# Reordering of output matmuls, routing transposes, logits and placement on the tensor and scalar engines at the end of the first attention block

A Trainium2 kernel in raw Bass for eight cores, reviewed for correctness before it was run.

## The reference

~~~python
import numpy as np
import jax
import jax.numpy as jnp
def _softmax(x, axis=-1):
    return jax.nn.softmax(x, axis=axis)
def _gelu(x):
    return jax.nn.gelu(x, approximate=True)
def _silu(x):
    return jax.nn.silu(x)
def _sigmoid(x):
    return jax.nn.sigmoid(x)
def _layernorm(x, axis=-1, eps=1e-5):
    m = jnp.mean(x, axis=axis, keepdims=True)
    v = jnp.var(x, axis=axis, keepdims=True)
    return (x - m) / jnp.sqrt(v + eps)
def _scatter_add(tgt, idx, src, axis=0):
    return tgt.at[idx].add(src)
def _segment_sum(src, seg, n):
    return jax.ops.segment_sum(src, seg, n)
kernel_name = 'mk_hybrid_d1_jaxref_1024_26705f'
def setup_inputs(seed: int = 0):
    np.random.seed(seed)
    _w = jnp.asarray
    def _L0_attn_a_setup():
        import jax, jax.numpy as jnp
        import numpy as np
        B, L, D = (8, 4096, 1024)
        LN_EPS = 1e-05
        def _linear_attn(q, k, v):
            d = q.shape[-1]
            q = jax.nn.softmax(q, axis=-1) * d ** (-0.5)
            k = jax.nn.softmax(k, axis=-2)
            context = jnp.einsum('bld,ble->bde', k, v)
            return jnp.einsum('bld,bde->ble', q, context)
        def _layernorm(x, gamma, beta):
            mu = jnp.mean(x, axis=-1, keepdims=True)
            var = jnp.var(x, axis=-1, keepdims=True)
            return (x - mu) * jax.lax.rsqrt(var + LN_EPS) * gamma + beta
        key = jax.random.key(seed)
        ks = jax.random.split(key, 5)
        scale = 1.0 / np.sqrt(D)
        return {'x': jax.random.normal(ks[0], (B, L, D), dtype=jnp.float32), 'Wq': jax.random.normal(ks[1], (D, D), dtype=jnp.float32) * scale, 'Wk': jax.random.normal(ks[2], (D, D), dtype=jnp.float32) * scale, 'Wv': jax.random.normal(ks[3], (D, D), dtype=jnp.float32) * scale, 'Wo': jax.random.normal(ks[4], (D, D), dtype=jnp.float32) * scale, 'bo': jnp.zeros((D,), dtype=jnp.float32), 'gamma': jnp.ones((D,), dtype=jnp.float32), 'beta': jnp.zeros((D,), dtype=jnp.float32)}
    _L0_attn_a_in = _L0_attn_a_setup()
    def _L0_attn_b_setup():
        import jax, jax.numpy as jnp
        import numpy as np
        N_HEAD = 16
        D_MODEL = 1024
        HEAD_DIM = D_MODEL // N_HEAD
        LAMBDA_INIT = 0.8 - 0.6 * float(np.exp(-0.3 * 1))
        def _rms_norm(x):
            eps = jnp.finfo(x.dtype).eps
            return x * jax.lax.rsqrt(jnp.mean(jnp.square(x), axis=-1, keepdims=True) + eps)
        def _rotary_cos_sin(T, dim, base=10000.0):
            inv_freq = 1.0 / base ** (jnp.arange(0, dim, 2, dtype=jnp.float32) / dim)
            freqs = jnp.outer(jnp.arange(T, dtype=jnp.float32), inv_freq)
            return (jnp.cos(freqs), jnp.sin(freqs))
        def _apply_rotary(x, cos, sin):
            d = x.shape[-1] // 2
            c = cos[None, :, None, None, :]
            s = sin[None, :, None, None, :]
            x1, x2 = (x[..., :d], x[..., d:])
            return jnp.concatenate([x1 * c + x2 * s, -x1 * s + x2 * c], axis=-1)
        def _causal_attn(q, k, v, scale):
            T = q.shape[1]
            scores = jnp.einsum('bthd,bshd->bhts', q, k) * scale
            mask = jnp.tril(jnp.ones((T, T), dtype=bool))
            scores = jnp.where(mask, scores, -jnp.inf)
            w = jax.nn.softmax(scores, axis=-1)
            return jnp.einsum('bhts,bshd->bthd', w, v)
        key = jax.random.key(seed)
        ks = jax.random.split(key, 10)
        B, T, D = (1, 2048, D_MODEL)
        std = 0.02
        return {'x': jax.random.normal(ks[0], (B, T, D), jnp.float32), 'Wq': jax.random.normal(ks[1], (D, D), jnp.float32) * std, 'Wk': jax.random.normal(ks[2], (D, D), jnp.float32) * std, 'Wv': jax.random.normal(ks[3], (D, D), jnp.float32) * std, 'Wproj': jax.random.normal(ks[4], (D, D), jnp.float32) * std, 'lambda_q1': jax.random.normal(ks[5], (HEAD_DIM // 2,), jnp.float32) * 0.1, 'lambda_k1': jax.random.normal(ks[6], (HEAD_DIM // 2,), jnp.float32) * 0.1, 'lambda_q2': jax.random.normal(ks[7], (HEAD_DIM // 2,), jnp.float32) * 0.1, 'lambda_k2': jax.random.normal(ks[8], (HEAD_DIM // 2,), jnp.float32) * 0.1}
    _L0_attn_b_in = _L0_attn_b_setup()
    def _L0_ffn_setup():
        import jax, jax.numpy as jnp
        import numpy as np
        D_MODEL = 1024
        HIDDEN = int(4 * D_MODEL * 2 / 3)
        NUM_EXPERTS = 8
        TOP_K = 2
        B, T = (4, 4096)
        key = jax.random.key(seed)
        ks = jax.random.split(key, 10)
        s = 0.02
        return {'x': jax.random.normal(ks[0], (B, T, D_MODEL), dtype=jnp.float32), 'Wr': jax.random.normal(ks[1], (D_MODEL, NUM_EXPERTS), dtype=jnp.float32) * s, 'br': jnp.zeros((NUM_EXPERTS,), dtype=jnp.float32), 'W1': jax.random.normal(ks[2], (NUM_EXPERTS, D_MODEL, HIDDEN), dtype=jnp.float32) * s, 'b1': jnp.zeros((NUM_EXPERTS, HIDDEN), dtype=jnp.float32), 'W2': jax.random.normal(ks[3], (NUM_EXPERTS, D_MODEL, HIDDEN), dtype=jnp.float32) * s, 'b2': jnp.zeros((NUM_EXPERTS, HIDDEN), dtype=jnp.float32), 'W3': jax.random.normal(ks[4], (NUM_EXPERTS, HIDDEN, D_MODEL), dtype=jnp.float32) * s, 'b3': jnp.zeros((NUM_EXPERTS, D_MODEL), dtype=jnp.float32)}
    _L0_ffn_in = _L0_ffn_setup()
    _d = {
        "L0_attn_a_x": _L0_attn_a_in["x"],
        "L0_attn_a_Wq": _L0_attn_a_in["Wq"],
        "L0_attn_a_Wk": _L0_attn_a_in["Wk"],
        "L0_attn_a_Wv": _L0_attn_a_in["Wv"],
        "L0_attn_a_Wo": _L0_attn_a_in["Wo"],
        "L0_attn_a_bo": _L0_attn_a_in["bo"],
        "L0_attn_a_gamma": _L0_attn_a_in["gamma"],
        "L0_attn_a_beta": _L0_attn_a_in["beta"],
        "L0_attn_b_Wq": _L0_attn_b_in["Wq"],
        "L0_attn_b_Wk": _L0_attn_b_in["Wk"],
        "L0_attn_b_Wv": _L0_attn_b_in["Wv"],
        "L0_attn_b_Wproj": _L0_attn_b_in["Wproj"],
        "L0_attn_b_lambda_q1": _L0_attn_b_in["lambda_q1"],
        "L0_attn_b_lambda_k1": _L0_attn_b_in["lambda_k1"],
        "L0_attn_b_lambda_q2": _L0_attn_b_in["lambda_q2"],
        "L0_attn_b_lambda_k2": _L0_attn_b_in["lambda_k2"],
        "L0_ffn_Wr": _L0_ffn_in["Wr"],
        "L0_ffn_br": _L0_ffn_in["br"],
        "L0_ffn_W1": _L0_ffn_in["W1"],
        "L0_ffn_b1": _L0_ffn_in["b1"],
        "L0_ffn_W2": _L0_ffn_in["W2"],
        "L0_ffn_b2": _L0_ffn_in["b2"],
        "L0_ffn_W3": _L0_ffn_in["W3"],
        "L0_ffn_b3": _L0_ffn_in["b3"],
    }
    _x0 = _d["L0_attn_a_x"]
    _d["L0_attn_a_x"] = jax.random.normal(jax.random.fold_in(jax.random.key(seed), 1), (8, 2048, 1024), dtype=_x0.dtype)
    del _x0
    return _d
def reference(L0_attn_a_x, L0_attn_a_Wq, L0_attn_a_Wk, L0_attn_a_Wv, L0_attn_a_Wo, L0_attn_a_bo, L0_attn_a_gamma, L0_attn_a_beta, L0_attn_b_Wq, L0_attn_b_Wk, L0_attn_b_Wv, L0_attn_b_Wproj, L0_attn_b_lambda_q1, L0_attn_b_lambda_k1, L0_attn_b_lambda_q2, L0_attn_b_lambda_k2, L0_ffn_Wr, L0_ffn_br, L0_ffn_W1, L0_ffn_b1, L0_ffn_W2, L0_ffn_b2, L0_ffn_W3, L0_ffn_b3):
    def _L0_attn_a_ref(x, Wq, Wk, Wv, Wo, bo, gamma, beta):
        import jax, jax.numpy as jnp
        import numpy as np
        B, L, D = (8, 4096, 1024)
        LN_EPS = 1e-05
        def _linear_attn(q, k, v):
            d = q.shape[-1]
            q = jax.nn.softmax(q, axis=-1) * d ** (-0.5)
            k = jax.nn.softmax(k, axis=-2)
            context = jnp.einsum('bld,ble->bde', k, v)
            return jnp.einsum('bld,bde->ble', q, context)
        def _layernorm(x, gamma, beta):
            mu = jnp.mean(x, axis=-1, keepdims=True)
            var = jnp.var(x, axis=-1, keepdims=True)
            return (x - mu) * jax.lax.rsqrt(var + LN_EPS) * gamma + beta
        q = jnp.einsum('bld,de->ble', x, Wq)
        k = jnp.einsum('bld,de->ble', x, Wk)
        v = jnp.einsum('bld,de->ble', x, Wv)
        attn = _linear_attn(q, k, v)
        out = jnp.einsum('ble,ed->bld', attn, Wo) + bo
        return _layernorm(x + out, gamma, beta)
    def _L0_attn_b_ref(x, Wq, Wk, Wv, Wproj, lambda_q1, lambda_k1, lambda_q2, lambda_k2):
        import jax, jax.numpy as jnp
        import numpy as np
        N_HEAD = 16
        D_MODEL = 1024
        HEAD_DIM = D_MODEL // N_HEAD
        LAMBDA_INIT = 0.8 - 0.6 * float(np.exp(-0.3 * 1))
        def _rms_norm(x):
            eps = jnp.finfo(x.dtype).eps
            return x * jax.lax.rsqrt(jnp.mean(jnp.square(x), axis=-1, keepdims=True) + eps)
        def _rotary_cos_sin(T, dim, base=10000.0):
            inv_freq = 1.0 / base ** (jnp.arange(0, dim, 2, dtype=jnp.float32) / dim)
            freqs = jnp.outer(jnp.arange(T, dtype=jnp.float32), inv_freq)
            return (jnp.cos(freqs), jnp.sin(freqs))
        def _apply_rotary(x, cos, sin):
            d = x.shape[-1] // 2
            c = cos[None, :, None, None, :]
            s = sin[None, :, None, None, :]
            x1, x2 = (x[..., :d], x[..., d:])
            return jnp.concatenate([x1 * c + x2 * s, -x1 * s + x2 * c], axis=-1)
        def _causal_attn(q, k, v, scale):
            T = q.shape[1]
            scores = jnp.einsum('bthd,bshd->bhts', q, k) * scale
            mask = jnp.tril(jnp.ones((T, T), dtype=bool))
            scores = jnp.where(mask, scores, -jnp.inf)
            w = jax.nn.softmax(scores, axis=-1)
            return jnp.einsum('bhts,bshd->bthd', w, v)
        B, T, D = x.shape
        nh, hd = (N_HEAD, HEAD_DIM)
        q = (x @ Wq.T).reshape(B, T, 2, nh // 2, hd)
        k = (x @ Wk.T).reshape(B, T, 2, nh // 2, hd)
        v = (x @ Wv.T).reshape(B, T, nh // 2, 2 * hd)
        q, k = (_rms_norm(q), _rms_norm(k))
        cos, sin = _rotary_cos_sin(T, hd)
        q, k = (_apply_rotary(q, cos, sin), _apply_rotary(k, cos, sin))
        q1, q2 = (q[:, :, 0], q[:, :, 1])
        k1, k2 = (k[:, :, 0], k[:, :, 1])
        scale = 1.0 / jnp.sqrt(jnp.asarray(hd, x.dtype))
        y1 = _causal_attn(q1, k1, v, scale)
        y2 = _causal_attn(q2, k2, v, scale)
        lambda_1 = jnp.exp(jnp.sum(lambda_q1 * lambda_k1))
        lambda_2 = jnp.exp(jnp.sum(lambda_q2 * lambda_k2))
        lambda_full = lambda_1 - lambda_2 + LAMBDA_INIT
        y = (y1 - lambda_full * y2).reshape(B, T, D)
        return y @ Wproj.T
    def _L0_ffn_ref(x, Wr, br, W1, b1, W2, b2, W3, b3):
        import jax, jax.numpy as jnp
        import numpy as np
        D_MODEL = 1024
        HIDDEN = int(4 * D_MODEL * 2 / 3)
        NUM_EXPERTS = 8
        TOP_K = 2
        B, T = (4, 4096)
        logits = jnp.einsum('btd,de->bte', x, Wr) + br
        top_w, top_idx = jax.lax.top_k(logits, TOP_K)
        top_w = jax.nn.softmax(top_w, axis=-1)
        gate = jnp.sum(jax.nn.one_hot(top_idx, NUM_EXPERTS, dtype=x.dtype) * top_w[..., None], axis=-2)
        out = jnp.zeros_like(x)
        for e in range(NUM_EXPERTS):
            h = (x @ W1[e] + b1[e]) * jax.nn.silu(x @ W2[e] + b2[e])
            out = out + gate[..., e:e + 1] * (h @ W3[e] + b3[e])
        return out
    x = L0_attn_a_x
    x = x + _L0_attn_a_ref(_layernorm(x, axis=-1), L0_attn_a_Wq, L0_attn_a_Wk, L0_attn_a_Wv, L0_attn_a_Wo, L0_attn_a_bo, L0_attn_a_gamma, L0_attn_a_beta)
    x = x + _L0_ffn_ref(_layernorm(x, axis=-1), L0_ffn_Wr, L0_ffn_br, L0_ffn_W1, L0_ffn_b1, L0_ffn_W2, L0_ffn_b2, L0_ffn_W3, L0_ffn_b3)
    x = x + _L0_attn_b_ref(_layernorm(x, axis=-1), L0_attn_b_Wq, L0_attn_b_Wk, L0_attn_b_Wv, L0_attn_b_Wproj, L0_attn_b_lambda_q1, L0_attn_b_lambda_k1, L0_attn_b_lambda_q2, L0_attn_b_lambda_k2)
    x = x + _L0_ffn_ref(_layernorm(x, axis=-1), L0_ffn_Wr, L0_ffn_br, L0_ffn_W1, L0_ffn_b1, L0_ffn_W2, L0_ffn_b2, L0_ffn_W3, L0_ffn_b3)
    return x
~~~

## The kernel before

This version passed the check below.

Parts that the change does not touch are left out, as marked.

~~~python
import numpy as np
import ml_dtypes
import concourse.bass as bass
import concourse.mybir as mybir
from concourse.bass_utils import run_bass_kernel_spmd
F32 = mybir.dt.float32
BF16 = mybir.dt.bfloat16
U32 = mybir.dt.uint32
I32 = mybir.dt.int32
AF = mybir.ActivationFunctionType
ALU = mybir.AluOpType
AX = mybir.AxisListType
T = 2048
D = 1024
NLC = 16
NDK = 8
LT = 512
NLT = 4
H_RAW = 2730
HPAD = 2816
NHK = 22
NEXP = 8
LN_EPS = 1e-5
RMS_EPS = float(np.finfo(np.float32).eps)
LAMBDA_INIT = 0.8 - 0.6 * float(np.exp(-0.3 * 1))
NHEAD = 8
HD = 64
VDE = 129
PBF_COLS = 65536
PF_COLS = 18944
CAP = 560
TAIL = CAP - 512
REM = 42
NST = 5
REG = 2112
UNITS = 33
RING = 24
DUMP = 640
CONSTS = 10
XB = 5
XR = 4
X1 = 5
ZR = 3
GROUPS = ((0, 4), (4, 8), (8, 12), (12, 14), (14, 16))
NG = len(GROUPS)
EARLY = (tuple(range(12)), (0, 1, 2, 3, 4, 5) + tuple(range(12, 24)))
OVER_SEMS = ("o_arrive", "o_go", "o_done", "o_tab", "o_vec", "o_xg", "o_w3", "o_w12", "o_hmm", "o_yg", "o_sc0",
             "o_sc1", "o_sc2", "o_sc3", "o_xmm", "o_xtev", "o_sev", "o_hev", "o_ymm", "o_act", "o_dve")
B_WEIGHTS = ("bWq", "bWk", "bWv", "bWp")
class Lane:
    def __init__(self, eng, own):
        self.e = eng
        self.own = own
        self.n = 0
        self.reg = None
    def flag(self):
        if self.reg is None:
            self.reg = self.e.alloc_register("flag")
        return self.reg
# ... lines 60 to 102 left out
class Kernel:
    def __init__(self):
# ... lines 105 to 107 left out
        self.shared = [nc.alloc_semaphore(f"stage{k}") for k in range(52)]
        self.sems.update((name, nc.alloc_semaphore(name)) for name in OVER_SEMS)
        dt = {}
        dt["x"] = nc.dram_tensor("x", [T, D], F32, kind="ExternalInput").ap()
        for w in ("aWq", "aWk", "aWv", "aWo"):
            dt[w] = nc.dram_tensor(w, [D, D], F32, kind="ExternalInput").ap()
        for v in ("bo_b", "gamma_b", "beta_b"):
            dt[v] = nc.dram_tensor(v, [128, D], F32, kind="ExternalInput").ap()
        for w in B_WEIGHTS:
            dt[w] = nc.dram_tensor(w, [128, NDK * D], F32, kind="ExternalInput").ap()
        dt["lam"] = nc.dram_tensor("lam", [128, 128], F32, kind="ExternalInput").ap()
        dt["Wr"] = nc.dram_tensor("Wr", [D, NEXP], F32, kind="ExternalInput").ap()
        dt["br_b"] = nc.dram_tensor("br_b", [128, NEXP], F32, kind="ExternalInput").ap()
        dt["W12"] = nc.dram_tensor("W12", [NEXP, NHK, 128, 2048], F32, kind="ExternalInput").ap()
        dt["W3"] = nc.dram_tensor("W3", [NEXP, NHK // 2, 128, 2048], F32, kind="ExternalInput").ap()
        dt["b12"] = nc.dram_tensor("b12", [128, 2 * NEXP * NHK], F32, kind="ExternalInput").ap()
        dt["b12e"] = nc.dram_tensor("b12e", [NEXP, 128, 2 * NHK], F32, kind="ExternalInput").ap()
        dt["b3"] = nc.dram_tensor("b3", [128, NEXP * D // 128], F32, kind="ExternalInput").ap()
        dt["b3p"] = nc.dram_tensor("b3p", [3, NEXP, D], BF16, kind="Internal").ap()
        dt["triu"] = nc.dram_tensor("triu", [128, 128], BF16, kind="ExternalInput").ap()
        dt["ones_sq"] = nc.dram_tensor("ones_sq", [128, 128], BF16, kind="ExternalInput").ap()
        dt["ident"] = nc.dram_tensor("ident", [128, 128], BF16, kind="ExternalInput").ap()
        dt["tri8"] = nc.dram_tensor("tri8", [128, 64], F32, kind="ExternalInput").ap()
        dt["ebase"] = nc.dram_tensor("ebase", [128, NEXP], F32, kind="ExternalInput").ap()
        dt["row_init"] = nc.dram_tensor("row_init", [128, 2 * NLC * 4], U32, kind="ExternalInput").ap()
        dt["slot_init"] = nc.dram_tensor("slot_init", [NEXP * REG, 4], U32, kind="ExternalInput").ap()
        dt["zrows"] = nc.dram_tensor("zrows", [DUMP, D], F32, kind="ExternalInput").ap()
        dt["over"] = nc.dram_tensor("over", [NEXP, 3], I32, kind="Internal").ap()
        dt["slots"] = nc.dram_tensor("slots", [NEXP * REG, 4], U32, kind="Internal").ap()
        dt["cos_t"] = nc.dram_tensor("cos_t", [T, HD], F32, kind="ExternalInput").ap()
        dt["sin_t"] = nc.dram_tensor("sin_t", [T, HD], F32, kind="ExternalInput").ap()
        dt["bmask"] = nc.dram_tensor("bmask", [128, 3], F32, kind="ExternalInput").ap()
        dt["tri"] = nc.dram_tensor("tri", [128, 128], BF16, kind="ExternalInput").ap()
        dt["y"] = nc.dram_tensor("y", [T + DUMP, D], F32, kind="ExternalOutput").ap()
        dt["xspill"] = nc.dram_tensor("xspill", [T + DUMP, D], F32, kind="Internal").ap()
        dt["nspill"] = nc.dram_tensor("nspill", [T, D], BF16, kind="Internal").ap()
        self.dt = dt
        self.pbf = nc.alloc_sbuf_tensor("pbf", [128, PBF_COLS], BF16)
        self.pf = nc.alloc_sbuf_tensor("pf", [128, PF_COLS], F32)
        self.stat = nc.alloc_sbuf_tensor("stat", [128, 256], F32)
        self.b12_sb = nc.alloc_sbuf_tensor("b12_sb", [128, 2 * NEXP * NHK], F32)
        self.br_sb = nc.alloc_sbuf_tensor("br_sb", [128, NEXP], F32)
        self.triu = nc.alloc_sbuf_tensor("triu_sb", [128, 128], BF16)
        self.ones_sq = nc.alloc_sbuf_tensor("ones_sq_sb", [128, 128], BF16)
        self.ident = nc.alloc_sbuf_tensor("ident_sb", [128, 128], BF16)
        self.tri8 = nc.alloc_sbuf_tensor("tri8_sb", [128, 64], F32)
        self.ebase = nc.alloc_sbuf_tensor("ebase_sb", [128, NEXP], F32)
        self.wr_bf = nc.alloc_sbuf_tensor("wr_bf", [128, NDK * 8], BF16)
        self.over = nc.alloc_sbuf_tensor("over_sb", [128, NEXP * 3], I32)
        self.anyover = nc.alloc_sbuf_tensor("anyover", [128, 1], I32)
        self.rowsrc = nc.alloc_sbuf_tensor("rowsrc", [128, 2 * NLC * 4], U32)
        self.b3 = nc.alloc_sbuf_tensor("b3_sb", [128, NEXP * D // 128], F32)
        self.b3p = nc.alloc_sbuf_tensor("b3p_sb", [128, 3 * NEXP * D // 128], BF16)
        self.layer = 0
        self.lam_sb = nc.alloc_sbuf_tensor("lam_sb", [128, 128], F32)
        self.tri_sb = nc.alloc_sbuf_tensor("tri_sb", [128, 128], BF16)
        self.lam_col = nc.alloc_sbuf_tensor("lam_col", [128, 1], F32)
        self.epst = nc.alloc_sbuf_tensor("epst", [128, 4], F32)
        self.P = [nc.alloc_psum_tensor(f"P{i}", [128, 1024], F32) for i in range(4)]
    def s(self, name):
        if name not in self.sems:
# ... lines 169 to 172 left out
            else:
                self.sems[name] = self.nc.alloc_semaphore(name)
# ... lines 175 to 177 left out
    def meet(self, lane):
# ... lines 179 to 181 left out
        e.nop().then_inc(s("bar"), 1)
        if lane.own is s("own_pool"):
            e.wait_ge(s("bar"), 5)
            block = range(self.shared[0].num, self.shared[-1].num + 1)
# ... lines 186 to 195 left out
    def r_buffers(self):
        second = self.pbf[:, 6 * 2048:8 * 2048].bitcast(F32)
        self.R = [Route(self.pbf[:, 21 * 2048:22 * 2048].bitcast(F32)), Route(second[:, 8 * VDE:2048])]
        self.ev2 = second[:, 0:8 * VDE]
    def group_end(self, t):
        ends = [hi - 1 for lo, hi in GROUPS]
        return ends.index(t) if t in ends else None
    def r_init(self, v, f):
        e, r = v.e, self.R[f]
# ... lines 205 to 208 left out
    def r_turn(self, e, bank, src):
        for k in range(NDK):
            m = e.transpose(bank.bitcast(BF16)[:, k * 128:k * 128 + 128], src[:, k * 128:k * 128 + 128], self.ident[:])
        m.then_inc(self.s("r_tm"), 1)
    def r_logits(self, e, f, t, bank, xT):
        s = self.s
        if t == 0:
# ... lines 216 to 218 left out
        if f * NLC + t >= 1:
            e.wait_ge(s("r_lg"), f * NLC + t)
        if t >= 2 and self.group_end(t - 2) is not None:
            e.wait_ge(s("r_idx"), f * NG + self.group_end(t - 2) + 1)
        for dk in range(NDK):
            m = e.matmul(bank[:, 0:8], xT[:, dk * 128:dk * 128 + 128], self.wr_bf[:, dk * 8:dk * 8 + 8],
                         start=(dk == 0), stop=(dk == NDK - 1))
        m.then_inc(s("r_lm"), 1)
    def r_place(self, e, f, g, bank):
        s, r = self.s, self.R[f]
        lo, hi = GROUPS[g]
        n = hi - lo + (hi == NLC)
        out = bank[:, 64:64 + n * 8]
        e.wait_ge(s("r_k"), f * NG + g + 1)
        e.matmul(out, self.triu[:], r.sel[:, 0:n * 8], start=True, stop=False)
        m = e.matmul(out.rearrange("p (t e) -> p t e", e=8), self.ones_sq[:],
# ... lines 235 to 247 left out
    def r_rank(self, v, f, g):
# ... lines 249 to 265 left out
        v.did(v.go().reduce_sum(r.rank[:, 0:n * 8], above.rearrange("p t e f -> p (t e) f"), axis=AX.X))
        v.go().tensor_scalar(r.sel[:, 0:n * 8], r.rank[:, 0:n * 8], 1.5, None, ALU.is_lt).then_inc(s("r_k"), 1)
        v.did(e.tensor_tensor(k, r.rank[:, 0:n * 8].unsqueeze(1).broadcast_to([128, 2, n * 8]),
                              r.zeroone[:].unsqueeze(2).broadcast_to([128, 2, n * 8]), ALU.is_equal))
# ... lines 270 to 272 left out
    def r_exp(self, e, f, g):
        s, r, n = self.s, self.R[f], GROUPS[g][1] - GROUPS[g][0]
        e.wait_ge(s("r_dd"), f * NG + g + 1)
        e.activation(r.e12[:, 0:n], r.dd[:, 0:n], AF.Exp, scale=-1.0).then_inc(s("r_ex"), 1)
    def r_slot(self, v, f, g, bank):
# ... lines 278 to 282 left out
        kv = r.kv[:, 0:2 * n * 8].rearrange("p (c t) -> p c t", c=2)
        e.wait_ge(s("r_ex"), f * NG + g + 1)
        v.did(v.go().tensor_scalar(r.w1d[:, 0:n], r.e12[:, 0:n], 1.0, None, ALU.add))
        v.did(v.go().reciprocal(gate[:, 0], r.w1d[:, 0:n]))
        v.did(v.go().tensor_tensor(gate[:, 1], r.e12[:, 0:n], gate[:, 0], ALU.mult))
        e.wait_ge(s("r_pm"), f * NG + g + 1)
        v.did(e.tensor_tensor(r.slotv[:, 0:n * 8].rearrange("p (t e) -> p t e", t=n),
                              bank[:, 64:64 + n * 8].rearrange("p (t e) -> p t e", t=n),
                              self.ebase[:].unsqueeze(1).broadcast_to([128, n, 8]), ALU.add))
        if hi == NLC:
            count = bank[:, 64 + n * 8:72 + n * 8]
            over = self.over.rearrange("p (e c) -> p e c", c=3)
            for c in range(3):
                v.did(e.tensor_scalar(over[:, :, c], count, CAP + 512 * c + 0.5, None, ALU.is_gt))
            v.did(e.reduce_max(r.most[:], count, axis=AX.X))
        v.did(v.go().tensor_tensor(kv, k, r.slotv[:, 0:n * 8].unsqueeze(1).broadcast_to([128, 2, n * 8]), ALU.mult))
# ... lines 299 to 301 left out
        if hi == NLC:
            v.go().tensor_scalar(self.anyover[:], r.most[:], CAP + 0.5, None, ALU.is_gt).then_inc(s("r_over"), 1)
            return
        v.did(e.reduce_sum(r.csum[:], r.sel[:, 0:n * 8].rearrange("p (t e) -> p e t", e=8), axis=AX.X))
        v.did(v.go().tensor_tensor(r.carry[:], r.carry[:], r.csum[:], ALU.add))
        if g == NG - 2:
            last = NLC - GROUPS[-1][0]
            v.did(v.go().memset(r.sel[:, last * 8:last * 8 + 8], 0.0))
    def r_vector(self, v, f, t, bank):
        self.r_take(v, f, t, bank)
        if t >= 1 and self.group_end(t - 1) is not None:
            self.r_slot(v, f, self.group_end(t - 1), bank)
        if self.group_end(t) is not None:
            self.r_rank(v, f, self.group_end(t))
        if t == NLC - 1:
            self.r_slot(v, f, NG - 1, bank)
    def r_scatter(self, e, f, lc):
        s, r = self.s, self.R[f]
        g = next(g for g, (lo, hi) in enumerate(GROUPS) if lo <= lc < hi)
        e.wait_ge(s("r_idx"), f * NG + g + 1)
        if lc == 0:
            e.wait_ge(s("f_slot0"), 16 * (f + 1))
        for c in range(2):
            k = c * NLC + lc
            e.indirect_dma_start(
                out=self.dt["slots"][:], out_offset=bass.IndirectOffsetOnAxis(ap=r.idx[:, k:k + 1], axis=0),
                in_=self.rowsrc[:, k * 4:k * 4 + 4], in_offset=None).then_inc(s("f_rows"), 16)
    def a_buffers(self):
        c = Carver(self.pbf)
# ... lines 331 to 351 left out
        self.M = xnT[:, 0:4 * D].bitcast(BF16)
        self.a_xT = self.eq
        late = self.wv[:, 4 * D:8 * D].bitcast(F32)
        self.a_z = [xnT[:, 4 * D:5 * D], xnT[:, 5 * D:6 * D], late[:, 0:D]]
# ... lines 356 to 500 left out
    def a_tensor(self, e):
# ... lines 502 to 531 left out
            elif i == 8:
                e.wait_ge(s("a_kTe"), 16)
            if i < 4:
                e.wait_ge(s("a_kexp"), 14 if i < 2 else 16)
            else:
                e.wait_ge(s("a_ge"), i - 3)
            for l in range(NLC):
                m = e.matmul(self.bank4(i), self.a_xn[:, l * D + jb * 128:l * D + jb * 128 + 128],
                             self.ek[:, l * D + h * 512:l * D + h * 512 + 512], start=(l == 0), stop=(l == NLC - 1))
            m.then_inc(s("a_gmm"), 1)
            if i < 2:
                self.a_tensor_ek(e, 14 + i)
        for i in range(16):
            h, ev = divmod(i, 8)
            if i == 0:
                e.wait_ge(s("a_wv"), 16)
                e.wait_ge(s("a_ge"), 13)
            if i < 4:
                e.wait_ge(s("a_ge"), i + 13)
            else:
                e.wait_ge(s("a_ce"), i - 3)
            for j in range(NDK):
                m = e.matmul(self.bank4(i), self.wv[:, j * D + ev * 128:j * D + ev * 128 + 128],
                             self.G[:, j * D + h * 512:j * D + h * 512 + 512], start=(j == 0), stop=(j == NDK - 1))
            m.then_inc(s("a_cmm"), 1)
            if i == 8:
                e.wait_ge(s("a_zp"), 1)
                for t in range(NLC):
                    m = e.transpose(P[2].bitcast(BF16)[0:6, t * 128:t * 128 + 128], self.zparts[:, t, 0:6], self.ident[:])
                m.then_inc(s("a_zTm"), 1)
        for i in range(16):
            dk, h = divmod(i, 2)
            if i == 0:
                e.wait_ge(s("a_wo"), 16)
            if i < 4:
                e.wait_ge(s("a_ce"), i + 13)
            else:
                e.wait_ge(s("a_me"), i - 3)
                if i == 8:
                    e.wait_ge(s("a_ce"), 16)
            for ev in range(NDK):
                m = e.matmul(self.bank4(i), self.ctx[:, ev * D + dk * 128:ev * D + dk * 128 + 128],
                             self.wo[:, ev * D + h * 512:ev * D + h * 512 + 512], start=(ev == 0), stop=(ev == NDK - 1))
            m.then_inc(s("a_mmm"), 1)
        route_t, route_l = P[1][:, 0:512], P[1][:, 512:1024]
        for i in range(NLC + 3):
            if i < NLC:
                self.a_tensor_out(e, i)
            t = i - 3
            if t < 0:
                continue
            if t >= 1 and self.group_end(t - 1) is not None:
                self.r_place(e, 0, self.group_end(t - 1), route_l)
            e.wait_ge(s("a_xn2"), t + 1)
            if t >= 1:
                e.wait_ge(s("r_te"), t)
            self.r_turn(e, route_t, self.a_xnb[t % 2])
            self.r_logits(e, 0, t, route_l, self.a_xT[t % 2])
        self.r_place(e, 0, NG - 1, route_l)
    def a_tensor_out(self, e, t):
        s = self.s
        if t == 0:
            e.wait_ge(s("a_me"), 16)
            e.wait_ge(s("a_zTe"), 1)
            e.wait_ge(s("a_bo"), 1)
        if t >= 3:
            e.wait_ge(s("a_z"), t - 2)
        for h in range(2):
            bank = self.a_out(t)[:, h * 512:h * 512 + 512]
            for dk in range(NDK):
                e.matmul(bank, self.eqT[:, t * D + dk * 128:t * D + dk * 128 + 128],
                         self.M[:, dk * D + h * 512:dk * D + h * 512 + 512], start=(dk == 0), stop=False)
            m = e.matmul(bank, self.zT[0:6, t * 128:t * 128 + 128], self.bo_parts[0:6, h * 512:h * 512 + 512],
                         start=False, stop=True)
        m.then_inc(s("a_omm"), 1)
    def a_out(self, t):
        return self.P[(2, 3, 0)[t % 3]]
    def a_scalar_rstd(self, a, t):
        e, s, r = a.e, self.s, self.rstds[:, t:t + 1]
        e.wait_ge(s("a_var"), t + 1)
        n = a.did(e.activation(r, self.a_mv[:, 2 * t + 1:2 * t + 2], AF.Ln, bias=self.epst[:, 0:1]))
        a.after(n)
        e.activation(r, r, AF.Exp, scale=-0.5).then_inc(s("a_rstd"), 1)
    def a_scalar_x(self, e, t):
        s = self.s
        e.wait_ge(s("a_xTm"), t + 1)
        e.activation(self.a_xnT.rearrange("p (k t) -> p k t", k=NDK)[:, :, t * 128:(t + 1) * 128],
                     self.a_bank(t)[0].rearrange("p (k t) -> p k t", k=NDK), AF.Copy).then_inc(s("a_xTe"), 1)
    def a_scalar_post(self, a, t):
        e, s, b = a.e, self.s, t % 2
        e.wait_ge(s("a_nv"), t + 1)
        n = a.did(e.activation(self.xrs[b], self.xvar[b], AF.Ln, bias=self.epst[:, 0:1], scale=-1.0))
        a.after(n)
        n = a.did(e.activation(self.xrs[b], self.xrs[b], AF.Exp, scale=-0.5))
        a.after(n)
        n = a.did(e.activation(self.nmr2[b], self.sx[b][:, 0:1], AF.Copy, scale=self.xrs[b]))
        if t >= 2:
            e.wait_ge(s(f"na{b}"), 16 * (t // 2))
            e.wait_ge(s("r_tm"), t - 1)
        a.after(n)
        e.activation(self.a_xnb[b][:], self.xb[t % X1][:], AF.Identity, scale=self.xrs[b],
                     bias=self.nmr2[b]).then_inc(s("a_xn2"), 1)
    def a_scalar_turned(self, e, t):
        s = self.s
        e.wait_ge(s("r_tm"), t + 1)
        if t >= 2:
            e.wait_ge(s("r_lm"), t - 1)
        e.activation(self.a_xT[t % 2][:], self.P[1][:, 0:512].bitcast(BF16), AF.Copy).then_inc(s("r_te"), 1)
    def a_scalar(self, a):
        e, s, P = a.e, self.s, self.P
        e.wait_ge(s("init"), 1)
        for t in range(3):
            self.a_scalar_rstd(a, t)
        self.a_scalar_x(e, 0)
        for t in range(NLC + 2):
            if t >= 2:
                e.wait_ge(s("a_eTm"), t - 1)
                e.activation(self.eqT[:, (t - 2) * D:(t - 1) * D], self.a_bank(t - 2)[1], AF.Copy).then_inc(s("a_eTe"), 1)
            if t + 1 < NLC:
                self.a_scalar_x(e, t + 1)
            if 1 <= t <= NLC:
                e.wait_ge(s("a_qmax"), t)
                if t >= 3:
                    e.wait_ge(s("a_eTm"), t - 2)
                e.activation(self.eq[(t - 1) % 2][:], P[(t - 1) % 2][:], AF.Exp, bias=self.nqm[:, t - 1:t],
                             accum_out=self.zq[:, t - 1:t]).then_inc(s("a_qexp"), 1)
            if t + 3 < NLC:
                self.a_scalar_rstd(a, t + 3)
        for i in range(16):
            b, h = divmod(i, 2)
            e.wait_ge(s("a_kmax"), b + 1)
            if i >= 4:
                e.wait_ge(s("a_kTm"), i - 3)
            e.activation(self.ekT[b % 2][:, h * 1024:h * 1024 + 1024], P[i % 3][:], AF.Exp, bias=self.nkm[:, b:b + 1],
                         accum_out=self.zk[:, i:i + 1]).then_inc(s("a_kexp"), 1)
        for i in range(16):
            h, jb = divmod(i, 8)
            e.wait_ge(s("a_gmm"), i + 1)
            e.activation(self.G[:, jb * D + h * 512:jb * D + h * 512 + 512], self.bank4(i), AF.Copy).then_inc(s("a_ge"), 1)
        for i in range(16):
            h, ev = divmod(i, 8)
            e.wait_ge(s("a_cmm"), i + 1)
            e.activation(self.ctx[:, ev * D + h * 512:ev * D + h * 512 + 512], self.bank4(i), AF.Copy).then_inc(s("a_ce"), 1)
        e.wait_ge(s("a_zTm"), 1)
        e.wait_ge(s("a_bo"), 1)
        e.activation(self.zT[0:6, :], P[2].bitcast(BF16)[0:6, :], AF.Copy).then_inc(s("a_zTe"), 1)
        for t in range(NLC):
            b = t % 2
            e.wait_ge(s("a_var2"), t + 1)
            n = a.did(e.activation(self.zrs[b], self.zmv[b][:, 1:2], AF.Ln, bias=self.epsz[:, t:t + 1]))
            a.after(n)
            e.activation(self.zrs[b], self.zrs[b], AF.Exp, scale=-0.5).then_inc(s("a_rstd2"), 1)
            if t >= 1:
                self.a_scalar_post(a, t - 1)
            if t >= 4 and self.group_end(t - 4) is not None:
                self.r_exp(e, 0, self.group_end(t - 4))
            if t >= 2:
                self.a_scalar_turned(e, t - 2)
            e.wait_ge(s("a_x1"), t + 1)
            n = a.did(e.activation(self.a_z[t % ZR][:], self.xb[t % X1][:], AF.Copy, scale=-1.0 / D,
                                   accum_out=self.sx[b][:, 0:1]))
            a.after(n)
            e.activation(self.a_z[t % ZR][:], self.xb[t % X1][:], AF.Square, scale=D ** -0.5,
                         accum_out=self.sx[b][:, 1:2]).then_inc(s("a_ss"), 1)
        self.a_scalar_post(a, NLC - 1)
        self.a_scalar_turned(e, NLC - 2)
        self.r_exp(e, 0, NG - 2)
        self.a_scalar_turned(e, NLC - 1)
        self.r_exp(e, 0, NG - 1)
    def a_vector_stats(self, v, t):
        e, s = v.e, self.s
        e.wait_ge(s(f"a_in{t % XB}"), 16 * (t // XB + 1))
        if t >= 1:
            e.wait_ge(s("a_var"), t)
        x = self.a_x[t % XB]
        v.did(e.bn_stats(self.a_bn[:, 0:6], x[:, 0:512]))
        n = v.did(e.bn_stats(self.a_bn[:, 6:12], x[:, 512:1024]))
        v.after(n)
        e.bn_aggr(self.a_mv[:, 2 * t:2 * t + 2], self.a_bn[:]).then_inc(s("a_var"), 1)
    def a_vector_norm(self, e, t):
        s = self.s
        e.wait_ge(s("a_rstd"), t + 1)
        e.tensor_scalar(self.a_xn[:, t * D:(t + 1) * D], self.a_x[t % XB][:], self.a_mv[:, 2 * t:2 * t + 1],
                        self.rstds[:, t:t + 1], ALU.subtract, ALU.mult).then_inc(s("a_xn"), 1)
    def a_vector_ek(self, e, i):
        s, (b, h) = self.s, divmod(i, 2)
        e.wait_ge(s("a_kTm"), i + 1)
        e.tensor_copy(self.ek.rearrange("p (t c) -> p t c", t=NLC)[:, h * 8:h * 8 + 8, b * 128:b * 128 + 128],
                      self.a_half(h).rearrange("p (t c) -> p t c", t=8)).then_inc(s("a_kTe"), 1)
    def a_vector(self, v):
        e, s, P = v.e, self.s, self.P
        v.did(e.memset(self.epst[:, 0:1], LN_EPS))
        v.did(e.memset(self.epst[:, 1:2], RMS_EPS))
        v.did(e.memset(self.epst[:, 2:3], float(np.log(0.125))))
        e.memset(self.epst[:, 3:4], 0.0).then_inc(s("init"), 1)
        for t in range(3):
            self.a_vector_stats(v, t)
        self.a_vector_norm(e, 0)
        self.a_vector_norm(e, 1)
        for t in range(NLC + 1):
            if t >= 1:
                e.wait_ge(s("a_qmm"), t)
                e.reduce_max(self.nqm[:, t - 1:t], P[(t - 1) % 2][:], axis=AX.X, negate=True).then_inc(s("a_qmax"), 1)
            if t + 2 < NLC:
                self.a_vector_norm(e, t + 2)
            if t + 3 < NLC:
                self.a_vector_stats(v, t + 3)
        for i in range(16):
            b, h = divmod(i, 2)
            e.wait_ge(s("a_kmm"), i + 1)
# ... lines 742 to 755 left out
        for i in range(16):
            dk, h = divmod(i, 2)
            e.wait_ge(s("a_mmm"), i + 1)
            e.tensor_scalar(self.M[:, dk * D + h * 512:dk * D + h * 512 + 512], self.bank4(i), self.rzk[:, dk:dk + 1],
                            None, ALU.mult).then_inc(s("a_me"), 1)
        self.r_init(v, 0)
        for t in range(NLC + 3):
# ... lines 763 to 768 left out
    def a_vector_bias(self, v):
# ... lines 770 to 783 left out
        v.did(v.go().tensor_tensor(self.bo[:], self.bo[:], b2[:], ALU.subtract))
        v.did(v.go().tensor_scalar(self.bo_parts[:], self.bo[:], self.bmask[:, 2:3], None, ALU.mult))
        v.did(v.go().scalar_tensor_tensor(self.bo_parts[:], b2[:], self.bmask[:, 1:2], self.bo_parts[:], ALU.mult, ALU.add))
        v.go().scalar_tensor_tensor(self.bo_parts[:], b1[:], self.bmask[:, 0:1], self.bo_parts[:], ALU.mult,
# ... lines 788 to 790 left out
        z = self.zparts
        v.did(e.tensor_scalar(self.zq[:], self.zq[:], 32.0, None, ALU.mult))
        v.did(v.go().tensor_tensor(self.cz[:], self.zq[:], self.rstds[:], ALU.mult))
        v.did(v.go().reciprocal(self.cz[:], self.cz[:]))
# ... lines 795 to 893 left out
    def f_gather(self, e, f, ex):
# ... lines 895 to 900 left out
        for i in range(NST):
            rows = 128 if i < NST - 1 else TAIL
            e.indirect_dma_start(
                out=self.xg[0:rows, i * 1024:(i + 1) * 1024], out_offset=None, in_=self.dt["nspill"][:],
                in_offset=bass.IndirectOffsetOnAxis(ap=self.tab[ex % 2][0:rows, i * 4:i * 4 + 1], axis=0),
            ).then_inc(s(f"f_xg{i}"), 16)
    def f_scatter(self, e, f, ex, i, dst):
        s, n = self.s, f * NEXP + ex
        rows = 128 if i < NST - 1 else TAIL
        e.wait_ge(s("f_yg"), NST * n + i + 1)
        if i == 0 and ex > 0:
            for k in range(NST):
                e.wait_ge(s(f"f_sc{k}"), 16 * n)
        e.indirect_dma_start(
            out=dst[:], out_offset=bass.IndirectOffsetOnAxis(ap=self.tab[ex % 2][0:rows, i * 4 + 1:i * 4 + 2], axis=0),
            in_=self.ys[i][0:rows, :], in_offset=None, compute_op=ALU.add,
        ).then_inc(s(f"f_sc{i}"), 16)
    def f_pool(self, g, f, dst):
# ... lines 919 to 922 left out
        for j in range(RING):
            if j not in EARLY[f]:
                self.f_unit(e, f, j)
        self.f_rest(e, f * NEXP)
# ... lines 927 to 929 left out
        for j in range(RING, NEXP * UNITS + RING):
            ex, i = divmod(j - RING, UNITS)
            if i == 1 and ex > 0:
                self.f_scatter(e, f, ex - 1, NST - 1, dst)
                if ex < NEXP:
                    self.f_rest(e, f * NEXP + ex)
            if i == 4 and ex + 1 < NEXP:
                self.f_gather(e, f, ex + 1)
            if i == NHK:
                for k in range(NST - 1):
                    self.f_scatter(e, f, ex, k, dst)
            if j < NEXP * UNITS:
                self.f_unit(e, f, j)
            if f == 0 and j == NEXP * UNITS:
                flag = self.load_flag(g)
                with e.If_cmp(flag, 0, "IS_EQ"):
# ... lines 946 to 971 left out
    def f_out(self, e, n, tt):
# ... lines 973 to 977 left out
        for hk in range(NHK):
# ... lines 979 to 982 left out
            if tt == 0:
                e.wait_ge(s("f_hev"), NHK * n + hk + 1)
            if tt == 0 and hk % 2 == 0:
                e.wait_ge(s(f"f_w{slot}"), count)
            elif tt == 0 and hk == NHK - 1:
                e.wait_ge(s("f_w3r"), 32 * (n + 1))
            for h in range(2):
                lo = 64 * h if tt == NST - 1 else 0
                m = e.matmul(bank[lo:lo + rows, h * 512:h * 512 + 512],
                             self.hT[0:k, hk * CAP + tt * 128:hk * CAP + tt * 128 + rows],
                             w3[0:k, h * 512:h * 512 + 512], start=(hk == 0), stop=(hk == NHK - 1))
            if tt == NST - 1 and hk % 2 == 1 and hk < NHK - 1:
                m.then_inc(s("f_wfree"), 1)
        m.then_inc(s("f_ymm"), 1)
    def f_tensor(self, e, f, lane):
# ... lines 998 to 1000 left out
        for ex in range(NEXP):
            n = f * NEXP + ex
            for hk in range(NHK):
# ... lines 1004 to 1006 left out
                if hk == 0:
                    e.wait_ge(s("f_xtev"), NST * (n + 1))
                if hk == 0 and ex > 0:
                    e.wait_ge(s("f_yg"), NST * n - 2)
                if hk == 1 and n > 0:
                    e.wait_ge(s("f_yg"), NST * n)
                if hk >= 2:
                    e.wait_ge(s("f_hev"), NHK * n + hk - 1)
                if hk == NHK - 1:
                    self.f_hidden_rest(e, P[1], self.ring[slot], CAP // 2).then_inc(s("f_hmm"), 1)
                    continue
                for w, bank in ((0, a), (1, b)):
                    for dk in range(NDK):
# ... lines 1020 to 1026 left out
            for tt in range(NST):
                if tt < 3 and not last:
                    for i in ((0, 1), (2, 3), (4,))[tt]:
                        self.f_turn(e, n + 1, i)
# ... lines 1031 to 1062 left out
    def f_scalar(self, a, f):
# ... lines 1064 to 1067 left out
        for ex in range(NEXP):
# ... lines 1069 to 1079 left out
            for tt in range(NST):
                if tt < 3 and ex < NEXP - 1:
                    for i in ((0, 1), (2, 3), (4,))[tt]:
                        self.f_turn_out(a, n + 1, i)
# ... lines 1084 to 1123 left out
    def o_pool(self, e, ex, c, dst):
# ... lines 1125 to 1133 left out
        for i in range(4):
            e.indirect_dma_start(
                out=self.xg[:, i * 1024:(i + 1) * 1024], out_offset=None, in_=dt["nspill"][:],
                in_offset=bass.IndirectOffsetOnAxis(ap=self.tabo[:, i * 4:i * 4 + 1], axis=0),
            ).then_inc(s("o_xg"), 16)
# ... lines 1139 to 1143 left out
        for i in range(4):
            e.wait_ge(s("o_yg"), i + 1)
            e.indirect_dma_start(
                out=dst[:], out_offset=bass.IndirectOffsetOnAxis(ap=self.tabo[:, i * 4 + 1:i * 4 + 2], axis=0),
                in_=self.ys[i % 2][:], in_offset=None, compute_op=ALU.add).then_inc(s(f"o_sc{i}"), 16)
        for i in range(4):
            e.wait_ge(s(f"o_sc{i}"), 16)
# ... lines 1151 to 1155 left out
    def o_tensor(self, e):
# ... lines 1157 to 1167 left out
        for hk in range(NHK):
# ... lines 1169 to 1172 left out
            if hk == NHK - 1:
# ... lines 1174 to 1176 left out
                m.then_inc(s("o_hmm"), 1)
                continue
            for w in range(2):
                for dk in range(NDK):
# ... lines 1181 to 1342 left out
    def b_pool(self, g):
# ... lines 1344 to 1362 left out
        for sg, qt, hp, m_, kt in self.b_steps():
            if kt < 4 * qt + 3:
                continue
            self.b_pool_unit(g, qt, hp, m_)
            if qt >= 2 and hp < 2:
                self.r_scatter(e, 1, (qt - 2) * 4 + hp * 2 + m_)
            if qt < NLT - 1:
                continue
            e.wait_ge(s("b_smm"), sg + 1)
            for j in (12 + hp, 20 + hp) if m_ == 0 else (16 + hp,):
# ... lines 1373 to 1378 left out
    def b_pool_unit(self, g, qt, hp, m_):
# ... lines 1380 to 1384 left out
        if m_ == 0:
# ... lines 1386 to 1388 left out
            return
        if hp == 0 and qt >= 2:
            e.wait_ge(s("b_yTm"), 4 * (qt - 1))
        n = g.did(e.tensor_tensor(ev, ev, rz[:].unsqueeze(2).broadcast_to([128, 8, 128]), ALU.mult))
# ... lines 1393 to 1432 left out
    def b_values(self, e, sg, qt, hp, m_, kt):
# ... lines 1434 to 1437 left out
        for k in range(2 * j0, 8):
            j, a = divmod(k, 2)
            if kt == 0 and u > 0 and k % 3 == 0:
                e.wait_ge(s(f"b_ac{k // 3}"), u)
            m = e.matmul(self.acc(k), self.E[sg % 4][:, a * 512 + j * 128:a * 512 + j * 128 + 128],
                         self.vx[:, (kt * 8 + hp * 2 + a) * VDE:(kt * 8 + hp * 2 + a + 1) * VDE],
                         start=(kt == 0 and k % 3 == 0), stop=(kt == 4 * qt + j), skip_group_check=True)
        m.then_inc(s("b_pv"), 1)
    def b_out_bank(self, n, h):
        return self.P[3][:, 512:1024] if n < 12 else self.P[n % 2][:, h * 512:h * 512 + 512]
    def b_tensor_turn(self, e, n):
        s = self.s
        e.wait_ge(s("b_nrm"), (n // 4 + 1) * 8)
        if n >= 1:
            e.wait_ge(s("b_yTe"), n)
            e.wait_ge(s("r_lg"), NLC + min(n, 12))
            if n <= 12 and n % 4 == 0:
                e.wait_ge(s("r_idx"), NG + n // 4)
        self.b_turn(e, self.P[3][:, 512:1024].bitcast(BF16),
                    self.yb[n // 4 % 2][:, n % 4 * 1024:n % 4 * 1024 + 1024]).then_inc(s("b_yTm"), 1)
    def b_tensor_out(self, e, n, h):
        s = self.s
        e.wait_ge(s("b_yTe"), n + 1)
        if n == 0 and h == 0:
            e.wait_ge(s("b_wp"), 64)
        if n < 12 and h == 1:
            e.wait_ge(s("b_oe"), 2 * n + 1)
        if n in (12, 13) and h == 0:
            e.wait_ge(s("b_exp"), 320)
        if n >= 14 and h == 0:
            e.wait_ge(s("b_oe"), 2 * n - 2)
        for ik in range(NDK):
# ... lines 1470 to 1473 left out
    def b_tensor(self, e):
# ... lines 1475 to 1507 left out
        for sg, qt, hp, m_, kt in steps:
# ... lines 1509 to 1511 left out
            for name, n in self.b_late(qt, hp, m_, kt):
# ... lines 1513 to 1519 left out
                elif name == "logits":
                    self.r_logits(e, 1, n, P[3][:, 512:1024], self.yT[n % 2])
                elif name == "place":
                    self.r_place(e, 1, n, P[3][:, 512:1024])
        self.b_tensor_turn(e, 12)
        self.b_tensor_turn(e, 13)
# ... lines 1526 to 1535 left out
        self.b_tensor_turn2(e, 14)
        self.r_place(e, 1, NG - 2, P[2][:, 512:1024])
        self.b_tensor_logits(e, 14)
        self.b_tensor_turn2(e, 15)
        self.b_tensor_logits(e, 15)
        self.r_place(e, 1, NG - 1, P[2][:, 512:1024])
    def b_tensor_outs(self, e, n):
        self.b_tensor_out(e, n, 0)
# ... lines 1544 to 1553 left out
    def b_tensor_logits(self, e, t):
        self.r_logits(e, 1, t, self.P[2][:, 512:1024], self.E[t % 4])
    def b_tensor_k(self, e, bank, t):
        s = self.s
# ... lines 1558 to 1687 left out
    def b_vector_norm(self, v, t):
# ... lines 1689 to 1695 left out
        v.after(n)
        e.tensor_scalar(self.nmean[b], self.mv[b][:, 0:1], -1.0, None, ALU.mult).then_inc(s("b_var"), 1)
    def b_vector_rotate(self, e, bank, t, aa, bb):
        shape = [128, 16, 2, 32]
# ... lines 1700 to 1789 left out
    def b_vector_unit(self, v, sg, qt, hp, m_, bank):
# ... lines 1791 to 1805 left out
        else:
            n = v.did(e.reciprocal(rz[:], sums))
            v.after(n)
            e.tensor_scalar(rz[:], rz[:], self.lam_col[:], None, ALU.mult).then_inc(s("b_rz"), 1)
    def b_vector_yT(self, e, n):
        s = self.s
# ... lines 1812 to 1900 left out
def _pack_inputs(inputs, T, ncores=8):
    f32 = np.float32
    x = np.ascontiguousarray(np.asarray(inputs["L0_attn_a_x"], dtype=f32)[:, :T])
    B = x.shape[0]
# ... lines 1905 to 1990 left out
~~~

## The change

The tail of the linear-attention block interleaves output projection tiles with the first FFN's router: transpose of the normalized row tile, logits, and per-group placement. The change runs output tiles four ahead and issues each tile's logits one trip after its transpose, so the tensor engine does not stall on ScalarE's copy of that transpose. ScalarE takes its PSUM copy one trip later to match. Near the end, placement of the next-to-last group moves behind the last transpose so that it does not delay that transpose.

~~~diff
--- before.py
+++ after.py
@@ -573,21 +573,23 @@
                 m = e.matmul(self.bank4(i), self.ctx[:, ev * D + dk * 128:ev * D + dk * 128 + 128],
                              self.wo[:, ev * D + h * 512:ev * D + h * 512 + 512], start=(ev == 0), stop=(ev == NDK - 1))
             m.then_inc(s("a_mmm"), 1)
         route_t, route_l = P[1][:, 0:512], P[1][:, 512:1024]
-        for i in range(NLC + 3):
-            if i < NLC:
-                self.a_tensor_out(e, i)
-            t = i - 3
-            if t < 0:
-                continue
-            if t >= 1 and self.group_end(t - 1) is not None:
-                self.r_place(e, 0, self.group_end(t - 1), route_l)
+        for t in range(4):
+            self.a_tensor_out(e, t)
+        for t in range(NLC):
+            if 2 <= t < NLC - 1 and self.group_end(t - 2) is not None:
+                self.r_place(e, 0, self.group_end(t - 2), route_l)
+            if t >= 1:
+                self.r_logits(e, 0, t - 1, route_l, self.a_xT[(t - 1) % 2])
             e.wait_ge(s("a_xn2"), t + 1)
             if t >= 1:
                 e.wait_ge(s("r_te"), t)
             self.r_turn(e, route_t, self.a_xnb[t % 2])
-            self.r_logits(e, 0, t, route_l, self.a_xT[t % 2])
+            if t + 4 < NLC:
+                self.a_tensor_out(e, t + 4)
+        self.r_place(e, 0, NG - 2, route_l)
+        self.r_logits(e, 0, NLC - 1, route_l, self.a_xT[(NLC - 1) % 2])
         self.r_place(e, 0, NG - 1, route_l)
     def a_tensor_out(self, e, t):
         s = self.s
         if t == 0:
@@ -684,16 +686,17 @@
             if t >= 1:
                 self.a_scalar_post(a, t - 1)
             if t >= 4 and self.group_end(t - 4) is not None:
                 self.r_exp(e, 0, self.group_end(t - 4))
-            if t >= 2:
-                self.a_scalar_turned(e, t - 2)
+            if t >= 3:
+                self.a_scalar_turned(e, t - 3)
             e.wait_ge(s("a_x1"), t + 1)
             n = a.did(e.activation(self.a_z[t % ZR][:], self.xb[t % X1][:], AF.Copy, scale=-1.0 / D,
                                    accum_out=self.sx[b][:, 0:1]))
             a.after(n)
             e.activation(self.a_z[t % ZR][:], self.xb[t % X1][:], AF.Square, scale=D ** -0.5,
                          accum_out=self.sx[b][:, 1:2]).then_inc(s("a_ss"), 1)
+        self.a_scalar_turned(e, NLC - 3)
         self.a_scalar_post(a, NLC - 1)
         self.a_scalar_turned(e, NLC - 2)
         self.r_exp(e, 0, NG - 2)
         self.a_scalar_turned(e, NLC - 1)
~~~

## The check

The check is the build for the chip, then a run in the instruction-level simulator with its race detector on. The run must end, and the outputs must be finite and agree with the reference within bounds. The ways it can end:

A. it passes
B. a data race: two accesses to the same memory (SBUF, PSUM or DRAM) that nothing orders, a PSUM bank conflict among them
C. a semaphore race: a wait that different increments can meet, or an increment or clear that is not ordered with a wait and can change what the wait sees
D. deadlock or hang: instructions wait on each other for ever, whether the build finds the cycle, the simulator stops, or the run times out
E. NaN or inf turns up in an output or on the way
F. wrong values: finite, but they differ from the reference by more than the check allows
G. a read of memory that was never written or still holds another tile's data, or an access out of bounds
H. the build refuses the kernel: no space, an operand or instruction that the hardware rules do not allow, or a check of the builder such as low-precision accumulation
I. the chip stops the program with an error

## The review, before the run

**Order in the logits bank (`route_l`, `P[1][:, 512:1024]`).** This place carries the most risk. Three accesses share the bank:
- The tensor engine writes logits to columns 0:8.
- The tensor engine writes placement from column 64 up.
- VectorE reads the logits in `r_take` and the placement in `r_slot`.

Column separation is not enough. The Trainium skill's PSUM page says two engines on one bank and quadrant collide even at disjoint columns. The kernel already follows this. `r_logits` waits for `r_idx` of the group ending at `t - 2`, although logits and placement share no byte.

**Groups 0 to 2.** They end at tiles 3, 7 and 11. In trip t, `r_place(group_end(t-2))` runs just before `r_logits(t-1)`, which is the old relative order. `r_k` for the group follows `r_take` of its last tile, and no newer logits are in the bank. These are safe.

**Group 3, which ends at tile 13.** The guard `2 <= t < NLC - 1` excludes t = 15, so the sequence becomes logits 14, turn 15, `r_place(NG - 2)`, logits 15. Before its first matmul `r_place` shows a single wait, `r_k >= 4`. That increment comes from `r_rank(3)` inside `r_vector(13)`, which VectorE runs before `r_take(14)`. So `r_k` = 4 does not show that logits 14 have been read.

The tensor engine's other waits before this placement do not help:
- `a_xn2 >= 16` comes from ScalarE's post(15), which depends on `a_nv` 16.
- `r_te >= 15` comes from turned(14).
- `r_lg >= 14`, taken by logits 14, covers `r_take(13)` only.

`r_lg >= 15` would close the gap, but it is first awaited by logits 15, after the placement. `a_nv` 16 cannot reasonably follow `r_vector(14)`. That call's `r_slot(3)` needs this placement, which sits behind turn 15 and `a_xn2` 16, so such an order would deadlock. The placement write and VectorE's logits read of tile 14 are therefore unordered in one bank. The old code placed group 3 before logits 14 and had no such pair.

**Last group.** Its placement waits for `r_k` 5, which follows `r_take(15)`; `r_slot(3)` is earlier in VectorE's order. Safe.

**Transpose bank and SBUF buffers.**
- Turn t waits `r_te >= t`, so the previous copy is done.
- `a_xT[t % 2]` is guarded by `r_lm >= t - 1` in `a_scalar_turned`.
- `a_xnb[t % 2]` is guarded by `r_tm >= t - 1` and the `na` semaphore.
- Logits called right after the transpose were already correct before, so the wait for their own `r_te` must be inside the omitted part of `r_logits`.

**Output banks.** `a_out` rotates P[2], P[3], P[0]. Tile t waits `a_z >= t - 2`, so the fourth prologue tile waits for the first to be drained. Tiles 0 to 3 plus t + 4 for t = 0 to 11 make 16. P[1] is not in the rotation.

**Counts.** There are 16 turns, 16 logits (0 to 14 in the loop, 15 after) and 5 placements (3 + 1 + 1). ScalarE's copies are 0 to 12 in the loop, then 13, 14 and 15.

**Deadlock.** Logits τ−3 now need turned(τ−3) in scalar trip τ, behind post(τ−1) and so behind `a_nv` τ. This ends if VectorE publishes that statistic before `r_vector(τ−3)` in the same trip. Those lines are omitted, so a small risk remains. At the tail, turn 15 precedes placement 3 and `r_exp(3)` precedes turned(15); no cycle shows.

**Numerics, shapes, initialization.** Operands are unchanged. Placement's `start=True` clears bits, not logits data, so values should stay right even when the order varies.

Least trust: `self.r_place(e, 0, NG - 2, route_l)` after the loop.

A 0.20, B 0.63, C 0.02, D 0.09, E 0.01, F 0.02, G 0.01, H 0.01, I 0.01

Forecast: B.

## The result

The version failed with a data race.

~~~text
PsumBankConflict: PSUM bank conflict (core 0): DVE READ(P1) and the earlier PE WRITE(P1) both use PSUM bank 3, partitions 0-31, and nothing orders them: the earlier instruction is PE instruction #1978 and engine DVE is only synchronized with PE instructions through #1967. Two engines may not access one 2048-byte PSUM bank within the same 32-partition quadrant at the same time, reads included and whether or not their bytes overlap (here partitions 0-127 on PE and 0-127 on DVE): the bank is one single-ported RAM per partition and the hardware does not arbitrate. On trn2 the NEFF runs to completion and NRT reports TRAINIUM_NC_ERROR_TYPE_PSUM_COLLISION (NRT_EXEC_COMPLETED_WITH_ERR, code 1004), a colliding read can return corrupted data and a colliding Activation or DVE write is mostly dropped; measured for every pairing of a PE write, an Activation read or write and a DVE read or write in one block, clean across quadrants and across banks. Order the two with a semaphore wait, or put them on different banks. (neuron-cc's scheduler fences such pairs, in a pass concourse does not run; Tile serializes the accesses to each PSUM bank.)
Prior Instruction I-2700 :  PE Matmult out=[dt.float32@P1_set+584:[[1024, 128], [1, 8]]] in=[dt.bfloat16@pbf_set+44160:[[65536, 128], [1, 8]], dt.bfloat16@ones_sq_sb_set:[[128, 128], [1, 128]]] start_tensor_calc=False stop_tensor_calc=True tile_size=(128, 128) tile_position=(0, 0)  update:S[r_pm]++1
Current Instruction I-31730 : DVE TensorTensor out=[dt.float32@pbf_set+21504:[[32768, 128], [1, 8]]] in=[dt.float32@P1_set+512:[[1024, 128], [1, 8]], dt.float32@br_sb_set:[[8, 128], [1, 8]]] op=AluOpType.add  update:S[r_lg]++1
~~~

## The repair

A later version passed the same check. Against the failing version:

~~~diff
--- before.py
+++ after.py
@@ -581,18 +581,19 @@
                 self.r_place(e, 0, self.group_end(t - 2), route_l)
             if t >= 1:
                 self.r_logits(e, 0, t - 1, route_l, self.a_xT[(t - 1) % 2])
             e.wait_ge(s("a_xn2"), t + 1)
             if t >= 1:
                 e.wait_ge(s("r_te"), t)
             self.r_turn(e, route_t, self.a_xnb[t % 2])
             if t + 4 < NLC:
                 self.a_tensor_out(e, t + 4)
+        e.wait_ge(s("r_lg"), NLC - 1)
         self.r_place(e, 0, NG - 2, route_l)
         self.r_logits(e, 0, NLC - 1, route_l, self.a_xT[(NLC - 1) % 2])
         self.r_place(e, 0, NG - 1, route_l)
     def a_tensor_out(self, e, t):
         s = self.s
         if t == 0:
             e.wait_ge(s("a_me"), 16)
             e.wait_ge(s("a_zTe"), 1)
             e.wait_ge(s("a_bo"), 1)
~~~

## Why

**The fault.** Two parts of the change combine. The guard `if 2 <= t < NLC - 1 and self.group_end(t - 2) is not None:` leaves out t = 15, which is where group 3 (tiles 12 and 13) would otherwise be placed. That placement becomes `self.r_place(e, 0, NG - 2, route_l)` after the loop. By then trip 15 has already issued `self.r_logits(e, 0, t - 1, ...)`, the logits of tile 14, into the same bank.

For groups 0 to 2 the placement still comes just before the next tile's logits, as it did for group 3 in the old code. At that point the only logits in the bank are those of the group's last tile. `r_place` waits `r_k`, which `r_rank` posts after `r_take` of that tile, so the read is known to be over.

For group 3 the wait is `r_k >= 4`. It is posted in `r_vector` for tile 13 and says nothing about `r_take` of tile 14. The tensor engine's other waits before the placement do not cover it either. `r_lg >= 14`, inside logits 14, covers reads up to tile 13. `a_xn2 >= 16` and `r_te >= 15` come from ScalarE work on the row tiles and their transposes. VectorE's `r_take(14)` precedes `r_slot(3)` in `r_vector`, so the `r_pm` wait comes after the read and cannot order it.

**The tool message.** The write is at `P1_set+584`, which is 512 + 72. Placement starts at bank column 64, so this is the second block of eight columns. As the last matmul (`update:S[r_pm]++1`) it fits a placement of n = 2. Group 3 is the only one: groups 0 to 2 have n = 4, and the last group has n = 2 + 1 = 3.

The read is at `P1_set+512`, columns 0:8, adds `br_sb` and posts `r_lg`. It is a logits read.

DVE is synchronized through PE #1967 and the write is #1978, eleven later. If #1967 is the last logits matmul of tile 14, the eight transposes of turn 15 take #1968 to #1975. Three placement matmuls then end at #1978. No `a_tensor_out` runs in trip 15, because `t + 4 < NLC` is false. The count assumes that waits are not numbered and that this placement has three matmuls; part of `r_place` is left out.

The columns do not overlap. The conflict is over the bank and its partitions.

**The repair.** The single added line, `e.wait_ge(s("r_lg"), NLC - 1)`, waits for 15. Each logits read posts `r_lg` once, so 15 means tiles 0 to 14 have been read before the placement writes. This is a real order between reader and writer, so it cures the fault and does not merely silence the check. The printed code shows no way for it to stall for ever: `r_take(14)` needs logits 14, which the tensor engine has issued by then, and it stands before VectorE's wait for this placement. The repaired version passed.

The wait for `r_lg` at 15 inside the following `r_logits` is then already met. The four-ahead output tiles, the later logits and the moved `a_scalar_turned` calls are unchanged in the passing version, as are the guard and the moved placement; with the wait added, none of them had to be undone.

**Not settled.** No run shows whether restoring the guard to include t = 15 would also pass. No run shows what time the reordering gains, or what the repair's wait costs.

## On a chip

It can do harm on a chip when the placement matmul and the logits read overlap in time. The Trainium skill's page "PSUM — Partial Sum Buffer" records that a TensorE write against a VectorE read on one bank and quadrant raises `PSUM_COLLISION` even at disjoint columns, and that the colliding reader mostly gets wrong data. Whether the two would overlap in a given run is not shown.

## The review in hindsight

The forecast was right, and it named the exact line and pair. The deciding step was to ask what `r_k` proves for the one placement that had moved: "So `r_k` = 4 does not show that logits 14 have been read." The review then went through three other waits the tensor engine takes before that point, `a_xn2`, `r_te` and `r_lg`, and gave the largest value awaited of each. It also found the missing value, `r_lg >= 15`, which is the wait the repair adds.

One sentence is too mild: "values should stay right even when the order varies". It holds for the written-bits and for bytes that do not overlap. On a chip, the rule the review itself cites for disjoint columns also means that a colliding read can return wrong data.

## What to carry to other kernels

When a write moves later in one engine's order, list what now lies between its old and new places in the same PSUM bank, and ask for each new neighbour which wait proves its reader is done. A wait that was sufficient in the old place may count an earlier tile than the one now in the bank. Check the peeled last trips on their own: here the loop's placements kept their order, and of the two after the loop the one for group 3 lost it. Disjoint columns are no protection, since the rule goes by bank and 32-partition quadrant.
